# A change to a kernel

A Trainium2 kernel in raw Bass. Each change is traced through the code before it is run; then its result is given, and at the end why.

## The inputs

From the reference program:

~~~python
kernel_name = 'mk_macaron_d2_jaxref_r4_8c5c6d'
~~~

The reference program's inputs, by name, type and shape:

~~~text
L0_attn_x: float32 [8, 512, 256]
L0_attn_wq: float32 [256, 256]
L0_attn_wk: float32 [256, 256]
L0_attn_wv: float32 [256, 256]
L0_attn_in_proj_w: float32 [768, 256]
L0_attn_in_proj_b: float32 [768]
L0_attn_out_w: float32 [256, 256]
L0_attn_out_b: float32 [256]
L0_ffn_Wg: float32 [256, 8]
L0_ffn_W1: float32 [8, 256, 1024]
L0_ffn_b1: float32 [8, 1024]
L0_ffn_W2: float32 [8, 1024, 256]
L0_ffn_b2: float32 [8, 256]
L1_attn_w_q: float32 [16, 256, 64]
L1_attn_w_k: float32 [16, 256, 64]
L1_attn_w_v: float32 [16, 256, 64]
L1_attn_w_o: float32 [1024, 256]
L1_ffn_gate_w: float32 [16, 256]
L1_ffn_w1: float32 [16, 256, 128]
L1_ffn_w2: float32 [16, 128, 256]
L1_ffn_w3: float32 [16, 256, 128]
L1_ffn_ws1: float32 [256, 256]
L1_ffn_ws2: float32 [256, 256]
L1_ffn_ws3: float32 [256, 256]
~~~

## The kernel

This version passes the check below. Parts that the changes do not touch are left out, as marked.

~~~python
import concourse.bass as bass
from concourse import mybir
from contextlib import ExitStack
import numpy as np
F32 = mybir.dt.float32
F32R = mybir.dt.float32r
BF16 = mybir.dt.bfloat16
I32 = mybir.dt.int32
ALU = mybir.AluOpType
ACT = mybir.ActivationFunctionType
AX = mybir.AxisListType
ds = bass.ds
P = 128
TOK, D = 4096, 256
NT = TOK // P
KC = D // P
# ... lines 17 to 19 left out
BATCH, SEQ = 8, 512
# ... lines 21 to 26 left out
ROW = D + E0
C_ID, C_BLK, C_TRI, C_POW, C_IOTA, C_PART, C_TILE, C_END = 0, 128, 256, 384, 416, 544, 545, 577
# ... lines 29 to 49 left out
        last = dve.bn_stats(stats[:, t], xs[:, t])
# ... lines 51 to 67 left out
class Pools:
# ... lines 69 to 71 left out
        self.packs, self.at = 0, self.PACK
        ctx.enter_context(nc.cleanup_on_exit())
    def sb(self, name, shape, dt=F32):
        words = int(np.prod(shape[1:]))
        if words > self.SMALL or dt not in (F32, I32) or shape[0] != P:
            return self.ctx.enter_context(self.nc.sbuf_tensor(f"{self.tag}_{name}", shape, dt))
        if self.at + words > self.PACK:
            self.pack = self.ctx.enter_context(self.nc.sbuf_tensor(f"{self.tag}_small{self.packs}", [P, self.PACK], F32))
            self.packs, self.at = self.packs + 1, 0
        part = self.pack[:, self.at:self.at + words]
        self.at += words
        if dt != F32:
            part = part.bitcast(dt)
        dims = "abcd"[:len(shape) - 1]
        if len(dims) > 1:
            part = part.rearrange(f"p ({' '.join(dims)}) -> p {' '.join(dims)}", **dict(zip(dims, shape[1:])))
        return part
    def ps(self, name, shape, dt=F32):
        return self.ctx.enter_context(self.nc.psum_tensor(f"{self.tag}_{name}", shape, dt))
    def sem(self, name):
        return self.nc.alloc_semaphore(name=f"{self.tag}_{name}")
def ffn0_route(nc, tag, x_in, x_out, rows, wg, const, idx):
    with ExitStack() as ctx:
        pool = Pools(nc, ctx, tag)
        sb, ps, sem = pool.sb, pool.ps, pool.sem
# ... lines 97 to 144 left out
        ident = const[:, C_ID:C_ID + P]
        same_expert = const[:, C_BLK:C_BLK + P]
        before = const[:, C_TRI:C_TRI + P]
        block = ctx.enter_context(nc.Block())
# ... lines 149 to 195 left out
        def _(pe):
# ... lines 197 to 222 left out
            pe.transpose(sm[0:1, 0:P], top[:, 0:1], ident).then_inc(pe_done, 1)
# ... lines 224 to 231 left out
            pe.matmul(sm[:, 2:4], same_expert, tot2[:], start=True, stop=True, skip_group_check=True).then_inc(pe_done, 1)
# ... lines 233 to 338 left out
def ffn0_experts(nc, tag, rows, x_out, w1, b1, w2, b2, const, idx):
    with ExitStack() as ctx:
        pool = Pools(nc, ctx, tag)
        sb, ps, sem = pool.sb, pool.ps, pool.sem
# ... lines 343 to 357 left out
        t_ps = ps("t_ps", [P, 2, 512])
# ... lines 359 to 369 left out
        ident = const[:, C_ID:C_ID + P]
        block = ctx.enter_context(nc.Block())
# ... lines 372 to 420 left out
        def _(pe):
            def transposes(e):
                pe.wait_ge(gathered, (e + 1) * (16 * CC))
                for j in range(CC // 2):
                    if j >= 2:
                        pe.wait_ge(x_lo_done, e * (CC // 2) + (j - 1))
                    for c in range(2):
                        for k in range(KC):
                            last = pe.transpose(t_ps[:, j % 2, (k * 2 + c) * P:(k * 2 + c + 1) * P],
                                                xg[:, 2 * j + c, k * P:(k + 1) * P], ident)
                    last.then_inc(t_ready, 1)
            def up(e, b, n):
# ... lines 433 to 438 left out
                for k in range(KC):
                    cols = slice(g * GTOK, (g + 1) * GTOK)
# ... lines 441 to 443 left out
            def down(e, b, n):
# ... lines 445 to 448 left out
                for t in range(GT):
                    cols = slice(t * P, (t + 1) * P)
# ... lines 451 to 467 left out
        @block.scalar
        def _(act):
            def split_w(e, b, n):
# ... lines 471 to 474 left out
                cols = slice(n * WP, (n + 1) * WP)
                act.activation(w_hi[:, b, cols], raw[:, b, cols], ACT.Copy).then_inc(w_hi_done, 1)
            def split_x(e):
                for j in range(CC // 2):
                    act.wait_ge(t_ready, e * (CC // 2) + (j + 1))
                    act.activation(x_hi[:, :, j * 2 * P:(j + 1) * 2 * P], t_ps[:, j % 2].rearrange("p (k c) -> p k c", k=KC),
# ... lines 481 to 515 left out
        @block.vector
        def _(dve):
            def split_w(e, b, n):
                dve.wait_ge(w_hi_done, e * N + (n + 1))
                cols = slice(n * WP, (n + 1) * WP)
                dve.tensor_tensor(w_lo[:, b, cols], raw[:, b, cols], w_hi[:, b, cols].bitcast(F32), ALU.subtract).then_inc(w_lo_done, 1)
            def split_x(e, b):
                dve.wait_ge(gathered, (e + 1) * (16 * CC))
                dve.tensor_copy(gates[:, b], xg_gate(e, b)).then_inc(gates_done, 1)
                for j in range(CC // 2):
                    dve.wait_ge(x_hi_done, e * (CC // 2) + (j + 1))
                    cols = slice(j * 2 * P, (j + 1) * 2 * P)
                    dve.tensor_tensor(x_lo[:, :, cols], t_ps[:, j % 2].rearrange("p (k c) -> p k c", k=KC),
# ... lines 529 to 563 left out
def moe(nc, tag, x_in, x_out, gate_w, w1, w3, w2, const):
    with ExitStack() as ctx:
        pool = Pools(nc, ctx, tag)
        sb, ps, sem = pool.sb, pool.ps, pool.sem
# ... lines 568 to 596 left out
        ident = const[:, C_ID:C_ID + P]
        block = ctx.enter_context(nc.Block())
        t_ps = [h1_ps, h3_ps]
        lg_ps = o_ps[:].rearrange("p b t d -> p (b t d)")[:, 0:NT * E1].rearrange("p (t e) -> p t e", e=E1)
        def w_of(part, b, which, k):
            c = (which * KC + k) * INTER
            return part[:, b, c:c + INTER]
        def w2_of(part, b):
            return part[:, b, 2 * KC * INTER:UCOL]
        def loads_of(u, b):
            return 48 * (u // 2 + 1) if isinstance(u, int) else u * 24 + (24 if b else 48)
        @block.sync
        def _(sp):
            def weights(u, b):
                for n, w in enumerate((w1, w3)):
# ... lines 612 to 627 left out
        @block.tensor
        def _(pe):
            def transposes(g):
# ... lines 631 to 633 left out
                for t in range(GT):
                    for k in range(KC):
                        last = pe.transpose(t_ps[k][:, g % 2, t * P:(t + 1) * P], xn[:, g % 2, t, k * P:(k + 1) * P], ident)
# ... lines 637 to 651 left out
            def up(b, g, first):
# ... lines 653 to 656 left out
                for which, out in ((0, h1_ps), (1, h3_ps)):
                    for k in range(KC):
                        cols = slice(g * GTOK, (g + 1) * GTOK)
# ... lines 660 to 662 left out
            def down(b, g, first):
# ... lines 664 to 669 left out
                for t in range(GT):
                    cols = slice(t * P, (t + 1) * P)
# ... lines 672 to 687 left out
        @block.scalar
        def _(act):
# ... lines 690 to 697 left out
            for g in range(NG):
                act.wait_ge(t_ready, g + 1)
                cols = slice(g * GTOK, (g + 1) * GTOK)
                for k in range(KC):
                    last = act.activation(x_hi[:, k, cols], t_ps[k][:, g % 2], ACT.Copy)
# ... lines 703 to 727 left out
        @block.vector
        def _(dve):
# ... lines 730 to 745 left out
            for g in range(NG):
# ... lines 747 to 749 left out
                cols = slice(g * GTOK, (g + 1) * GTOK)
                for k in range(KC):
                    last = dve.tensor_tensor(x_lo[:, k, cols], t_ps[k][:, g % 2], x_hi[:, k, cols].bitcast(F32), ALU.subtract)
# ... lines 753 to 830 left out
H0, DK0 = 16, 16
QT = SEQ // P
QUADS = H0 // 4
STEPS = 2 * QT
LEAD = STEPS + 3
RINGS = 3
def attention0(nc, tag, x_in, x_out, wq, wk, wv, wqi, wki, wvi, b_in, b_row, wo, rope, mask, const):
    SCALE = DK0 ** -0.5
    with ExitStack() as ctx:
        pool = Pools(nc, ctx, tag)
        sb, ps, sem = pool.sb, pool.ps, pool.sem
        WC = KC * D
        NW = 7
        w_hi, w_lo = sb("w_hi", [P, NW, WC], F32R), sb("w_lo", [P, NW, WC], F32R)
        bias = sb("bias", [P, 2, KC])
        rows_b = sb("rows_b", [P, 2, D])
        cos, sin = sb("cos", [P, SEQ]), sb("sin", [P, SEQ])
        ident_b, mask_b = sb("ident_b", [P, P], BF16), sb("mask_b", [P, P], BF16)
        place_c = sb("place_c", [P, 8, P], F32R)
        xs, xn, x_res, y = (sb(n, [P, GT, D]) for n in ("xs", "xn", "x_res", "y"))
        stats = sb("stats", [P, GT, 6])
        mean, var, rstd, tmp = (sb(n, [P, GT]) for n in ("mean", "var", "rstd", "tmp"))
        half = sb("half", [P, GT], I32)
        x_hi, x_lo = sb("x_hi", [P, KC, SEQ], F32R), sb("x_lo", [P, KC, SEQ], F32R)
        turn = sb("turn", [P, 4, SEQ])
        r_f, r_hi, r_lo = sb("r_f", [P, KC, SEQ]), sb("r_hi", [P, KC, SEQ], F32R), sb("r_lo", [P, KC, SEQ], F32R)
        c_hi = [sb(f"{n}_hi", [P, 2, KC, SEQ], F32R) for n in "qk"]
        c_lo = [sb(f"{n}_lo", [P, 2, KC, SEQ], F32R) for n in "qk"]
        stacked = [sb(f"{n}_all", [P, QUADS, 2, SEQ], F32R) for n in "qk"]
        v = sb("v", [P, 2, QT, H0, 2 * DK0])
# ... lines 861 to 868 left out
        s_ps, t_ps, z_ps, m_ps = (ps(n, [P, banks, 512]) for n, banks in (("s_ps", 2), ("t_ps", 2), ("z_ps", 1), ("m_ps", RINGS)))
        w_in, c_in, wh_done, wl_done, c_done = sem("w_in"), sem("c_in"), sem("wh_done"), sem("wl_done"), sem("c_done")
# ... lines 871 to 873 left out
        m_ready, m_done = sem("m_ready"), [sem(f"m_done{n}") for n in range(RINGS)]
        r_f_ready, r_hi_done, r_lo_done, gp_own = sem("r_f_ready"), sem("r_hi_done"), sem("r_lo_done"), sem("gp_own")
        c_hi_done = [sem("q_hi_done"), sem("k_hi_done")]
        s_ready, mx_ready, nm_ready = sem("s_ready"), sem("mx_ready"), sem("nm_ready")
        st_ready, p_ready, pv_ready, zf_ready = (sem(n) for n in ("st_ready", "p_ready", "pv_ready", "zf_ready"))
        z_hi_done, stored = sem("z_hi_done"), sem("stored")
        xv = x_in.rearrange("(b t p) d -> b p t d", t=GT, p=P)
        ov = x_out.rearrange("(b t p) d -> b p t d", t=GT, p=P)
        ident = const[:, C_ID:C_ID + P]
        raw = pt[:].rearrange("p a b c d -> p (a b c d)")[:, 0:NW * WC].rearrange("p (n c) -> p n c", n=NW)
        given = turn[:].rearrange("p a b -> p (a b)")[:, 0:9 * P].rearrange("p (n c) -> p n c", n=9)
# ... lines 885 to 892 stand in the diff
                            ("k2", (13, 14)), ("v1", (15, 16)), ("v2", (21, 23))):
            for m, s in enumerate(steps):
# ... lines 895 to 902 stand in the diff
            return job[0] in ("x", "q1", "k1", "q2", "k2", "v1", "v2") or (job[0] in ("sq", "sk") and job[1] >= 2) or job == ("n", 3)
        LAST = [job for job in ORDER if not is_next(job)]
        assert len(ORDER) % RINGS == 0
        def use(job, b):
            if b is None:
                return BEFORE.index(job)
            if b == 0:
                return len(BEFORE) + FIRST.index(job)
            n = len(BEFORE) + len(FIRST) + (b - 1) * len(ORDER)
            if b < BATCH - 1:
                return n + ORDER.index(job)
            return n + (LAST.index(job) if b == BATCH - 1 else len(LAST) - len(ORDER) + AFTER.index(job))
# ... lines 915 to 925 left out
        def wait_made(eng, job, b):
            eng.wait_ge(m_ready, ready(job, b))
# ... lines 928 to 943 left out
        def jobs_at(s, first, last_one):
            return [job for job in JOBS[s] if not (first and job in AFTER) and not (last_one and is_next(job))]
        @block.sync
        def _(sp):
            sp.dma_start(xs[:], xv[0]).then_inc(xs_in, 16)
            for n, w in enumerate((wq, wk, wv, wqi, wki, wvi, wo)):
                sp.dma_start(raw[:, n].rearrange("p (k c) -> p k c", k=KC), w.rearrange("(k p) c -> p k c", p=P)).then_inc(w_in, 16)
            sp.dma_start(given, mask).then_inc(c_in, 16)
# ... lines 952 to 971 left out
        @block.tensor
        def _(pe):
            def take(job, b):
                if earlier(uses_before(job, b)):
                    pe.wait_ge(m_done[bank(job, b)], uses_before(job, b))
                return m_ps[:, bank(job, b)]
            def do(job, b, buf):
# ... lines 979 to 992 stand in the diff
                    for qt in range(QT):
                        last = pe.transpose(out[:, qt * P:(qt + 1) * P], nm_wide[:, qt].bitcast(F32), ident)
                elif kind == "zt":
                    pe.wait_ge(zf_ready, b * QUADS + m)
                    out = take(job, b)
                    for qt in range(QT):
                        last = pe.transpose(out[:, qt * P:(qt + 1) * P], zf[:, (m + 1) % 2, qt * P:(qt + 1) * P], ident)
                elif kind == "zT":
                    if m == 0:
                        wait_taken(pe, ("zt", 0), b)
                    out = take(job, b)
                    for t in range(2):
                        for k in range(KC):
                            c = (t * KC + k) * P
                            last = pe.transpose(out[:, c:c + P], z[:, 2 * m + t, k * P:(k + 1) * P], ident)
                elif kind == "o":
                    wait_taken(pe, ("zT", m), b)
                    out = take(job, b)
# ... lines 1011 to 1015 left out
                elif kind == "x":
                    if m == 0:
                        pe.wait_ge(xn_ready, batch + 1)
                    out = take(job, b)
                    for t in range(GT):
                        last = pe.transpose(out[:, t * P:(t + 1) * P], xn[:, t, m * P:(m + 1) * P], ident)
                elif kind == "v2":
                    if m == 0:
                        pe.wait_ge(r_lo_done, batch * 3 + 3)
                    out = take(job, b)
                    for t in range(2):
                        cols = slice((2 * m + t) * P, (2 * m + t + 1) * P)
# ... lines 1028 to 1030 left out
                else:
                    n = "qkv".index(kind[0])
# ... lines 1033 to 1037 left out
                    out = take(job, b)
                    for k in range(KC):
                        c = k * D + m * P
                        last = mm3(pe, out, w_hi[:, w, c:c + P], w_lo[:, w, c:c + P], hi[:, k], lo[:, k], k == 0, k == KC - 1)
                last.then_inc(m_ready, 1)
# ... lines 1043 to 1056 stand in the diff
                    pe.wait_ge(p_ready, unit)
                kt, a = j // 2, j % 2
                width = SEQ - kt * P
                for h in range(2):
                    rows = slice(64 * h, 64 * h + 64)
# ... lines 1062 to 1072 stand in the diff
                if kt == 0 and earlier(quad):
                    pe.wait_ge(zf_ready, quad)
                for g in range(4):
                    last = pe.matmul(z_ps[32 * g:32 * g + 32, 0, kt * P:SEQ], v[:, buf, kt, 4 * o + g],
                                     pt[:, kt % 2, g // 2, g % 2, 0:SEQ - kt * P], start=(kt == 0), stop=(kt == QT - 1),
                                     skip_group_check=True)
                last.then_inc(pv_ready, 1)
            def batch(b, buf, first, last_one):
# ... lines 1081 to 1088 stand in the diff
                        if not (last_one and ahead >= QUADS * STEPS):
                            if ahead % STEPS < 2:
                                for kind in ("sq", "sk"):
                                    wait_taken(pe, (kind, o, ahead % STEPS), b)
                            scores(quad * STEPS + (j + LEAD), ahead // STEPS % QUADS, ahead % STEPS)
                        shifted(quad * STEPS + j, o, j)
                        if j % 2 and j >= 3:
# ... lines 1096 to 1101 stand in the diff
            pe.wait_ge(c_done, 3)
            for job in BEFORE[:-1]:
                if job == ("q2", 0):
                    pe.wait_ge(wl_done, 3)
                do(job, None, 0)
            for unit in range(LEAD):
                if unit % STEPS < 2:
                    for kind in ("sq", "sk"):
                        wait_taken(pe, (kind, 2 + unit // STEPS, unit % STEPS), None)
                scores(unit, unit // STEPS, unit % STEPS)
            do(("n", 3), None, 0)
            wait_taken(pe, ("n", 3), None)
            for m in range(2):
                wait_taken(pe, ("v2", m), None)
            over_batches(pe, batch)
            values(BATCH * QUADS - 1, QUADS - 1, QT - 1, 1)
            for job in AFTER:
                do(job, BATCH, 0)
        @block.scalar
        def _(act):
            def copy(out, in_, done, **more):
                act.activation(out, in_, ACT.Copy, **more).then_inc(done, 1)
            def exp(quad, o, j):
                kt, a = j // 2, j % 2
                act.wait_ge(st_ready, quad * STEPS + (j + 1))
# ... lines 1127 to 1130 left out
                act.activation(pt[:, kt % 2, a, :, 0:width], t_ps[:, :, 0:width], ACT.Exp).then_inc(p_ready, 1)
            def high(kind, batch, b):
                n = batch * 3 + "qkv".index(kind)
                act.wait_ge(r_f_ready, n + 1)
                if kind == "q":
                    if b is not None:
                        wait_made(act, ("v2", 1), None if isinstance(b, int) and b == 0 else b - 1)
                else:
                    wait_made(act, ("q2" if kind == "k" else "k2", 1), b)
                copy(r_hi[:], r_f[:], r_hi_done)
            def do(job, b, buf):
                kind, m = job[0], job[1]
                if kind in ("sq", "sk"):
                    wait_made(act, job, b)
                    if b is not None and not (isinstance(b, int) and b * QUADS + m < 2):
                        act.wait_ge(st_ready, b * (QUADS * STEPS) + (m - 1) * STEPS)
                    copy(stacked["qk".index(kind[1])][:, (m + 2) % QUADS, job[2]], m_ps[:, bank(job, b)], m_done[bank(job, b)])
                elif kind == "n":
                    wait_made(act, job, b)
                    if b is not None and not (isinstance(b, int) and b * QUADS + m < 1):
                        act.wait_ge(st_ready, b * (QUADS * STEPS) + m * STEPS)
                    copy(nm_rows[:, (m + 1) % 2], m_ps[:, bank(job, b)], m_done[bank(job, b)])
                elif kind == "zT":
                    wait_made(act, job, b)
                    if not isinstance(b, int) or b > 1:
                        wait_made(act, ("o", 1), b - 1)
                    copy(z_hi[:, m], m_ps[:, bank(job, b)], z_hi_done)
                elif kind == "x":
                    wait_made(act, job, b)
                    if b is not None:
                        wait_made(act, ("v1", 1), None if isinstance(b, int) and b == 0 else b - 1)
                    copy(x_hi[:, m], m_ps[:, bank(job, b)], x_hi_done)
                elif kind in ("q2", "k2"):
                    n = "qk".index(kind[0])
                    wait_made(act, job, b)
                    if b is not None and (not isinstance(b, int) or b > 0):
                        wait_made(act, ("zt", 2), b - 1)
                    act.activation(c_hi[n][:, buf, m], m_ps[:, bank(job, b)], ACT.Identity,
                                   bias=bias[:, n, m:m + 1]).then_inc(c_hi_done[n], 1)
            def values_out(quad, o, b):
# ... lines 1171 to 1173 left out
                        wait_made(act, ("zt", o - 2), b)
                elif not isinstance(b, int) or b > 0:
                    wait_made(act, ("zt", o + 2), b - 1)
                copy(zf[:, (o + 1) % 2], z_ps[:, 0], zf_ready)
            def batch(b, buf, first, last_one):
# ... lines 1179 to 1189 stand in the diff
                                    high(kind, b + 1, b)
            act.wait_ge(c_in, 80)
            copy(ident_b[:], ident, c_done)
            copy(mask_b[:], given[:, 0], c_done)
            copy(place_c[:], given[:, 1:9], c_done)
            act.wait_ge(w_in, 16 * NW)
            copy(w_hi[:, 0:3], raw[:, 0:3], wh_done)
            copy(w_hi[:, 3], raw[:, 3], wh_done, scale=SCALE)
            copy(w_hi[:, 4:NW], raw[:, 4:NW], wh_done)
            for job in BEFORE[:-1]:
                if job == ("q2", 0):
                    act.wait_ge(bias_ready, 1)
                    high("q", 0, None)
                if job == ("k2", 0):
                    high("k", 0, None)
                if job == ("v2", 0):
                    high("v", 0, None)
                do(job, None, 0)
            do(("n", 3), None, 0)
            over_batches(act, batch)
            values_out(BATCH * QUADS - 1, 0, BATCH)
            for job in AFTER:
                do(job, BATCH, 0)
        @block.gpsimd
        def _(gp):
            def rotate(kind, batch, b):
                n = batch * 3 + "qkv".index(kind)
# ... lines 1217 to 1221 left out
                gp.tensor_tensor(r_f[:, 0], turn[:, 0], turn[:, 1], ALU.add).then_inc(gp_own, 1)
                gp.tensor_tensor(r_f[:, 1], turn[:, 2], turn[:, 3], ALU.subtract).then_inc(r_f_ready, 1)
            def low(kind, batch, b):
                n = batch * 3 + "qkv".index(kind)
                gp.wait_ge(r_hi_done, n + 1)
                gp.tensor_tensor(r_lo[:], r_f[:], r_hi[:].bitcast(F32), ALU.subtract).then_inc(r_lo_done, 1)
            def batch(b, buf, first, last_one):
                if not last_one:
# ... lines 1230 to 1238 left out
        @block.vector
        def _(dve):
# ... lines 1241 to 1273 left out
            def next_norm(s, b):
# ... lines 1275 to 1280 left out
                    better_root()
                if s == 22:
                    better_root()
                    better_root()
                if s == 24:
                    normalise(0, 2, b)
# ... lines 1287 to 1293 stand in the diff
                dve.tensor_reduce(nm[:, o % 2, qt, 2 * a:2 * a + 2], s_ps[:, :, 0:(qt + 1) * P], AX.X, ALU.max,
                                  negate=True).then_inc(mx_ready, 1)
            def maxima_out(quad, par, b, before):
                dve.wait_ge(mx_ready, quad * STEPS + STEPS)
                if before is not None:
# ... lines 1299 to 1303 left out
            def do(job, b, buf):
# ... lines 1305 to 1309 left out
                elif kind in ("q1", "k1", "v1"):
                    n = batch * 3 + "qkv".index(kind[0])
# ... lines 1312 to 1314 left out
                    dve.tensor_tensor(turn[:, 2 * m], m_ps[:, bank(job, b)], cos[:], ALU.mult)
                    dve.tensor_tensor(turn[:, 3 - 2 * m], m_ps[:, bank(job, b)], sin[:], ALU.mult).then_inc(m_done[bank(job, b)], 1)
                elif kind in ("q2", "k2"):
                    n = "qk".index(kind[0])
                    dve.wait_ge(c_hi_done[n], batch * 2 + (m + 1))
                    dve.scalar_tensor_tensor(c_lo[n][:, buf, m], m_ps[:, bank(job, b)], bias[:, n, m:m + 1],
                                             c_hi[n][:, buf, m].bitcast(F32), ALU.add, ALU.subtract).then_inc(m_done[bank(job, b)], 1)
                elif kind == "v2":
                    wait_made(dve, job, b)
                    if b is not None and earlier(b):
                        dve.wait_ge(pv_ready, b * (QUADS * QT))
                    row = rows_b[:, 0].rearrange("p (o h i) -> p o h i", o=1, i=DK0).to_broadcast([P, 2, H0, DK0])
                    dve.tensor_tensor(v[:, buf, 2 * m:2 * m + 2, :, 0:DK0],
                                      m_ps[:, bank(job, b)].rearrange("p (t h i) -> p t h i", t=2, i=DK0), row,
                                      ALU.add).then_inc(m_done[bank(job, b)], 1)
                elif kind == "zt":
# ... lines 1331 to 1335 left out
                    st.link(dve.reciprocal(inv[:, m % 2], each[:, :, :, DK0]))
                    c = (m - 1) % QUADS * 4 * DK0
                    dve.tensor_tensor(z[:, :, c:c + 4 * DK0].rearrange("p t (g i) -> p t g i", g=4), each[:, :, :, 0:DK0],
                                      inv[:, m % 2].unsqueeze(3).to_broadcast([P, QT, 4, DK0]), ALU.mult).then_inc(m_done[bank(job, b)], 1)
# ... lines 1340 to 1342 left out
                elif kind == "o":
# ... lines 1344 to 1347 left out
                    rows = slice(2 * m, 2 * m + 2)
                    dve.tensor_tensor(y[:, rows], m_ps[:, bank(job, b)].rearrange("p (t d) -> p t d", t=2), x_res[:, rows],
                                      ALU.add).then_inc(m_done[bank(job, b)], 1)
            def batch(b, buf, first, last_one):
                for o in range(QUADS):
# ... lines 1353 to 1366 stand in the diff
            dve.memset(v[:, :, :, :, DK0:DK0 + 1], 1.0)
            dve.memset(nm_wide[:].bitcast(F32), 0.0)
            tile_stats(0)
            moments()
            first_root()
# ... lines 1372 to 1381 left out
            dve.wait_ge(c_done, 3)
            dve.wait_ge(bias_ready, 1)
            for job in BEFORE:
                do(job, None, 0)
# ... lines 1386 to 1392 left out
            for unit in range(LEAD):
                maximum(unit, unit // STEPS, unit // STEPS, unit % STEPS)
                if unit == STEPS - 1:
# ... lines 1396 to 1408 left out
            for job in AFTER:
                do(job, BATCH, 0)
H1, DK1 = 16, 64
PAIRS = H1 // 2
def attention1(nc, tag, x_in, x_out, wq, wk, wv, wo, const):
    SCALE = DK1 ** -0.5
    with ExitStack() as ctx:
        pool = Pools(nc, ctx, tag)
        sb, ps, sem = pool.sb, pool.ps, pool.sem
# ... lines 1418 to 1429 left out
        sums, inv = sb("sums", [P, 2, 2 * QT]), sb("inv", [P, 2, 2 * QT])
# ... lines 1431 to 1435 left out
        s_ps, t_ps, z_ps, m_ps = (ps(n, [P, banks, 512]) for n, banks in (("s_ps", 4), ("t_ps", 2), ("z_ps", 1), ("m_ps", 1)))
# ... lines 1437 to 1440 left out
        m_ready, m_done = sem("m_ready"), sem("m_done")
# ... lines 1442 to 1448 left out
        ident = const[:, C_ID:C_ID + P]
        raw = pt[:].rearrange("p a b c d -> p (a b c d)").rearrange("p (n c) -> p n c", n=4)
        block = ctx.enter_context(nc.Block())
        def job_at(pr, s):
            if s < 2:
                return "qk"[s], (pr + 1) % PAIRS
# ... lines 1455 to 1461 left out
        ORDER = []
        for pr in range(PAIRS):
            for s in range(QT):
                if (pr, s) == (2, 0):
                    ORDER.append("o1")
                if job_at(pr, s):
                    ORDER.append((pr, s))
                if (pr, s) == (1, 3):
                    ORDER.append("o0")
        BEFORE = ["x0", "x1", "q", "k", "v0", "v1"]
        def number(place, b):
            if b is None:
                return BEFORE.index(place)
            if isinstance(b, int) and b == BATCH:
                return len(BEFORE) + BATCH * len(ORDER) - 2 - len(BEFORE) + ("o0", "o1").index(place)
            at = ORDER.index(place)
            if isinstance(b, int) and b == 0:
                return len(BEFORE) + at - sum(ORDER.index(o) < at for o in ("o0", "o1"))
            return b * len(ORDER) + (len(BEFORE) + at - 2)
        def skipped(pr, s, last_one):
            return last_one and (pr == 7 or (pr == 6 and s >= 2))
        def bank_of(s):
            return (s % 2) * 2
        @block.sync
        def _(sp):
            views = [w.rearrange("(k p) c -> p k c", p=P) for w in (wq, wk, wv, wo)]
            sp.dma_start(xs[:], xv[0]).then_inc(xs_in, 16)
            for n, view in enumerate(views):
# ... lines 1490 to 1500 left out
        @block.tensor
        def _(pe):
            def take(place, b):
                n = number(place, b)
                if not isinstance(n, int) or n > 0:
                    pe.wait_ge(m_done, n)
            def turn_x(k, place, b, batch):
                if k == 0:
                    pe.wait_ge(xn_ready, batch + 1)
                take(place, b)
                for t in range(GT):
                    last = pe.transpose(m_ps[:, t * P:(t + 1) * P], xn[:, t, k * P:(k + 1) * P], ident)
                last.then_inc(m_ready, 1)
            def project(kind, pr, place, b):
                which = "qk".index(kind)
                take(place, b)
# ... lines 1517 to 1520 left out
                last.then_inc(m_ready, 1)
            def project_v(hf, t, place, b):
                take(place, b)
# ... lines 1524 to 1527 left out
                last.then_inc(m_ready, 1)
            def scores(pair, s, buf):
# ... lines 1530 to 1532 left out
                cols, bank = slice(s * P, (s + 1) * P), bank_of(s)
                passes = ((q_hi, k_hi), (q_hi, k_lo), (q_lo, k_hi))
                for n, (q, k) in enumerate(passes):
                    for h in range(2):
                        rows = slice(h * DK1, (h + 1) * DK1)
                        last = pe.matmul(s_ps[:, bank + h], q[rows, buf, cols], k[rows, buf], start=(n == 0), stop=(n == 2),
                                         skip_group_check=True)
                last.then_inc(s_ready, 1)
            def turn_p(pair, s):
                g = pair * QT + s
                for h in range(2):
# ... lines 1544 to 1548 left out
                    for kt in range(QT):
                        last = pe.transpose(t_ps[:, h, kt * P:(kt + 1) * P], prob[:, bank_of(s) + h, kt * P:(kt + 1) * P], ident)
                    last.then_inc(t_ready, 1)
            def spread_sums(pair, buf, more=1):
                pe.wait_ge(wide_ready, pair + 1)
                pe.wait_ge(pt_act, pair * QT + (QT + more))
                for qt in range(QT):
                    last = pe.transpose(t_ps[:, 0, qt * P:(qt + 1) * P], wide[:, buf, qt].rearrange("p h c -> p (h c)"), ident)
                last.then_inc(r_ready, 1)
            def values(pair, kt, pr, buf):
# ... lines 1559 to 1563 left out
                for h in range(2):
                    rows = slice(h * DK1, (h + 1) * DK1)
                    c = (pr % 4) * P + h * DK1
                    last = pe.matmul(z_ps[rows, 0], v[:, pr // 4, kt, c:c + DK1], pt[:, buf, h, kt], start=(kt == 0),
                                     stop=(kt == QT - 1), skip_group_check=True)
                if kt == QT - 1:
                    last.then_inc(pv_ready, 1)
            def outputs(hf, b):
                pe.wait_ge(z_lo_done, b * PAIRS)
                take(f"o{hf}", b)
                for t in range(2):
                    cols = slice((hf * 2 + t) * P, (hf * 2 + t + 1) * P)
# ... lines 1576 to 1578 left out
                last.then_inc(m_ready, 1)
            def job(pr, s, b):
                kind, at = job_at(pr, s)
                if kind == "x":
                    turn_x(at, (pr, s), b, b + 1)
                elif kind == "v":
                    project_v(*at, (pr, s), b)
                else:
                    project(kind, at, (pr, s), b)
            def batch(b, first, last_one):
                for pr in range(PAIRS):
                    pair, buf = b * PAIRS + pr, pr % 2
                    has_next = not (last_one and pr == PAIRS - 1)
                    has_prev = not (first and pr == 0)
                    for s in range(QT):
                        has_job = job_at(pr, s) and not skipped(pr, s, last_one)
# ... lines 1595 to 1636 left out
        @block.scalar
        def _(act):
            def copy(out, in_, done, scale=1.0):
                act.activation(out, in_, ACT.Copy, scale=scale).then_inc(done, 1)
            def exp(pair, s, buf):
# ... lines 1642 to 1645 left out
                for h in range(2):
                    at = bank_of(s) + h
                    if not isinstance(g, int) or g >= 2:
                        act.wait_ge(t_ready, g * 2 + (h - 3))
                    act.activation(prob[:, at], s_ps[:, at], ACT.Exp, bias=nmx[:, at:at + 1],
                                   accum_out=sums[:, buf, h * QT + s:h * QT + s + 1]).then_inc(p_ready, 1)
            def evac(pair, s, buf):
# ... lines 1653 to 1656 left out
                copy(pt[:, buf, 0, :, s * P:(s + 1) * P], t_ps[:, 0].rearrange("p (k q) -> p k q", k=QT), pt_act)
            def job(kind, at, buf, n, batch):
                act.wait_ge(m_ready, n + 1)
                if kind == "x":
                    copy(x_hi[:, at], m_ps, x_hi_done)
                elif kind == "q":
                    copy(q_hi[:, buf], m_ps, q_hi_done, SCALE)
                elif kind == "k":
                    copy(k_hi[:, buf], m_ps, k_hi_done)
                else:
                    used = batch * PAIRS - PAIRS // 2 * (1 - at[0])
                    if not isinstance(used, int) or used > 0:
                        act.wait_ge(pv_ready, used)
                    copy(v[:, at[0], at[1]], m_ps, m_done)
            def sums_out(pair):
# ... lines 1672 to 1674 left out
                copy(rt[:], t_ps[:, 0], rt_done)
            def z_hi_part(pair, c):
                act.wait_ge(zf_ready, pair + 1)
                copy(z_hi[:, c], zf[:], z_hi_done)
            def batch(b, first, last_one):
                for pr in range(PAIRS):
                    pair, buf = b * PAIRS + pr, pr % 2
                    has_next = not (last_one and pr == PAIRS - 1)
                    for s in range(QT):
                        late = (pr, s) == (2, 0) and not first
                        has_job = job_at(pr, s) and not skipped(pr, s, last_one)
                        if s == 1 and not (first and pr == 0):
                            sums_out(pair - 1)
                        if s == 1 and not (first and pr <= 1):
                            if pr == 2 and not first:
                                act.wait_ge(m_ready, number("o1", b) + 1)
                            z_hi_part(pair - 2, (pr - 2) % PAIRS)
                        if has_job and not late:
                            kind, at = job_at(pr, s)
                            job(kind, at, 1 - buf, number((pr, s), b), b + 1 if pr == 7 else b)
# ... lines 1695 to 1701 left out
            for n in range(4):
                act.wait_ge(w_in[n], 16)
                copy(w_hi[n][:], raw[:, n], wh_done)
# ... lines 1705 to 1723 left out
        @block.gpsimd
# ... lines 1725 to 1741 left out
        @block.vector
        def _(dve):
            st = Steps(dve, own)
            def maximum(pair, s):
                dve.wait_ge(s_ready, pair * QT + (s + 1))
                at = bank_of(s)
                dve.tensor_reduce(nmx[:, at:at + 2], s_ps[:, at:at + 2], AX.X, ALU.max, negate=True).then_inc(mx_ready, 1)
            def evac(pair, s, buf):
# ... lines 1750 to 1752 left out
                dve.tensor_copy(pt[:, buf, 1, :, s * P:(s + 1) * P], t_ps[:, 1].rearrange("p (k q) -> p k q", k=QT)).then_inc(pt_dve, 1)
# ... lines 1754 to 1797 left out
            def job(kind, at, buf, pair, batch):
                if kind == "x":
                    dve.wait_ge(x_hi_done, batch * KC + (at + 1))
                    lo(x_lo[:, at], m_ps, x_hi[:, at], m_done)
# ... lines 1802 to 1820 left out
            def residual(hf, b):
                dve.wait_ge(m_ready, number(f"o{hf}", b) + 1)
# ... lines 1823 to 1825 left out
                rows = slice(hf * 2, hf * 2 + 2)
                last = dve.tensor_tensor(y[:, rows], m_ps.rearrange("p (t d) -> p t d", t=2), x_sum[:, rows], ALU.add)
                last.then_inc(m_done, 1)
            def batch(b, first, last_one):
                for pr in range(PAIRS):
                    pair, buf = b * PAIRS + pr, pr % 2
                    has_next = not (last_one and pr == PAIRS - 1)
                    for s in range(QT):
                        late = (pr, s) == (2, 0) and not first
                        has_job = job_at(pr, s) and not skipped(pr, s, last_one)
# ... lines 1836 to 1849 left out
                        if not last_one:
# ... lines 1851 to 1888 left out
def program(nc, x, wg, w1, b1, w2, b2, wq, wk, wv, wqi, wki, wvi, b_in, b_row, wo, rope, mask,
            gate, m1, m3, m2, aq, ak, av, ao, constants, out):
    hold = [nc.dram_tensor(f"x{n}_dram", (TOK, D), F32, kind="Internal").ap() for n in range(2)]
    rows = nc.dram_tensor("rows_dram", (TOK, ROW), F32, kind="Internal").ap()
    with ExitStack() as ctx:
        const = ctx.enter_context(nc.sbuf_tensor("const", [P, C_END], F32))
        const_in = ctx.enter_context(nc.semaphore("const_in"))
        with nc.Block() as block:
            @block.sync
# ... lines 1898 to 1900 left out
        def ffn0(tag, x_in, x_out):
            with ExitStack() as held:
                idx = held.enter_context(nc.sbuf_tensor(f"{tag}_idx", [P, E0, CC], I32))
                ffn0_route(nc, tag + "r", x_in, x_out, rows, wg, const, idx)
                ffn0_experts(nc, tag + "e", rows, x_out, w1, b1, w2, b2, const, idx)
# ... lines 1906 to 1911 left out
def constants_array():
    c = np.zeros((P, C_END), np.float32)
    p = np.arange(P)
    c[:, C_ID:C_ID + P] = np.eye(P)
    c[:, C_BLK:C_BLK + P] = p[:, None] // SEG == p // SEG
    c[:, C_TRI:C_TRI + P] = (p[:, None] // SEG == p // SEG) & (p[:, None] < p)
    c[:, C_POW:C_POW + C_IOTA - C_POW] = 0.5 ** np.arange(C_IOTA - C_POW)
    c[:, C_IOTA:C_IOTA + P] = p
    c[:, C_PART] = p
    c[:, C_TILE:C_END] = np.arange(C_END - C_TILE)
    return c
def rotation_tables():
    theta = (10000.0 ** (-2.0 * (np.arange(D // 2) - 1.0) / D)).astype(np.float32)
    angle = np.arange(SEQ, dtype=np.float32)[:, None] * theta[None]
    return np.stack([np.cos(angle).T, np.sin(angle).T]).astype(np.float32)
def mask_array():
    p = np.arange(P)
    m = np.zeros((P, 9, P), np.float32)
    m[:, 0] = np.where(p[None] > p[:, None], -1e30, 0.0)
    to = p % 32 // DK0 * 64 + p % DK0
    for n, blocks in enumerate(((0, 1), (2,), (0, 2), (1,))):
        for block in blocks:
            m[p, 1 + n, to + block * DK0] = 1.0
    for h in range(4):
        for first in (0, 64):
            m[first + h, 5 + h] = m[first + 4 + h, 5 + h] = 1.0
    return m
def kernel(L0_attn_x, L0_attn_wq, L0_attn_wk, L0_attn_wv, L0_attn_in_proj_w, L0_attn_in_proj_b, L0_attn_out_w,
           L0_attn_out_b, L0_ffn_Wg, L0_ffn_W1, L0_ffn_b1, L0_ffn_W2, L0_ffn_b2, L1_attn_w_q, L1_attn_w_k,
           L1_attn_w_v, L1_attn_w_o, L1_ffn_gate_w, L1_ffn_w1, L1_ffn_w2, L1_ffn_w3, L1_ffn_ws1, L1_ffn_ws2,
           L1_ffn_ws3):
    import concourse.bacc as bacc
    from concourse.bass_utils import run_bass_kernel_spmd
    a = np.asarray
    perm = np.concatenate([np.arange(0, D, 2), np.arange(1, D, 2)])
    in_w, in_b = a(L0_attn_in_proj_w), a(L0_attn_in_proj_b)
    heads = lambda w: a(w).transpose(1, 0, 2).reshape(D, -1)
    both = lambda w, s: np.concatenate([a(w), a(s).reshape(D, 2, P).transpose(1, 0, 2)])
    arrays = {
# ... lines 1951 to 1963 left out
        "b_row": np.stack([in_b[2 * D:], a(L0_attn_out_b)]),
# ... lines 1965 to 1968 left out
        "m1": both(L1_ffn_w1, L1_ffn_ws1),
        "m3": both(L1_ffn_w3, L1_ffn_ws3),
        "m2": np.concatenate([a(L1_ffn_w2), a(L1_ffn_ws2).reshape(2, P, D)]),
# ... lines 1972 to 1978 left out
    given = {f"{name}_dram": np.ascontiguousarray(array) for name, array in arrays.items()}
# ... lines 1980 to 1982 left out
    result = run_bass_kernel_spmd(nc, [given], core_ids=[0])
    return result.results[0]["out_dram"].reshape(BATCH, SEQ, D)
~~~

## The check

Each version is built for the chip and then run in the instruction-level simulator with its race detector on. The run must end, and the outputs must be finite and agree with the reference within bounds. A version can fail by a data race, a semaphore race, a deadlock, NaN or inf, wrong values, a read of memory that it has not written, or a refusal by the build. The simulator fills memory that was never written with NaN and refuses most reads of bytes that still belong to an earlier tile.

## Change 1, to the kernel above

~~~diff
--- before.py
+++ after.py
@@ -885,8 +885,8 @@
         block = ctx.enter_context(nc.Block())
         JOBS = [[] for _ in range(QUADS * STEPS)]
         for o in range(QUADS):
-            for j, kind in enumerate(("sq", "sk", "sq", "sk")):
-                JOBS[o * STEPS + j].append((kind, o, j // 2))
+            for j, kind in ((0, "sq"), (2, "sk")):
+                JOBS[o * STEPS + j] += [(kind, o, 0), (kind, o, 1)]
             JOBS[o * STEPS + 4].append(("zt", o))
             JOBS[o * STEPS + 6].append(("n", o))
         for kind, steps in (("x", (0, 1)), ("q1", (3, 4)), ("k1", (5, 6)), ("zT", (7, 8)), ("q2", (9, 10)), ("o", (11, 12)),
@@ -895,8 +895,8 @@
                 JOBS[s].append((kind, m))
         ORDER = [job for jobs in JOBS for job in jobs]
         BEFORE = [(kind, m) for kind in ("x", "q1", "k1", "q2", "v1", "k2") for m in range(2)]
-        BEFORE += [(kind, 2, a) for a in range(2) for kind in ("sq", "sk")] + [("v2", 0), ("v2", 1)]
-        BEFORE += [(kind, 3, a) for a in range(2) for kind in ("sq", "sk")] + [("n", 3)]
+        BEFORE += [(kind, 2, a) for kind in ("sq", "sk") for a in range(2)] + [("v2", 0), ("v2", 1)]
+        BEFORE += [(kind, 3, a) for kind in ("sq", "sk") for a in range(2)] + [("n", 3)]
         AFTER = [("zt", 0)] + [(kind, m) for kind in ("zT", "o") for m in range(2)]
         FIRST = [job for job in ORDER if job not in AFTER]
         def is_next(job):
@@ -979,14 +979,20 @@
                 kind, m = job[0], job[1]
                 batch = 0 if b is None else b + 1
                 if kind in ("sq", "sk"):
-                    if m == 2 and job[2] == 0 and kind == "sq":
+                    if job[2] == 1:
+                        return
+                    if m == 2 and kind == "sq":
                         wait_all_taken(pe, [(which, half_) for which in ("q2", "k2") for half_ in range(2)], b, job)
-                    n, pair = "qk".index(kind[1]), (m + 2) % QUADS * 2 + job[2]
-                    rows, at = slice(pair % 4 * 32, pair % 4 * 32 + 32), pair // 4
-                    held = buf if m >= 2 else 1 - buf
-                    out = take(job, b)
-                    pe.matmul(out, place_c[rows, 2 * n], c_hi[n][rows, held, at], start=True, stop=False, skip_group_check=True)
-                    last = pe.matmul(out, place_c[rows, 2 * n + 1], c_lo[n][rows, held, at], start=False, stop=True, skip_group_check=True)
+                    n, held = "qk".index(kind[1]), buf if m >= 2 else 1 - buf
+                    both = [(take((kind, m, a), b), (m + 2) % QUADS * 2 + a) for a in range(2)]
+                    for part, compact in enumerate((c_hi[n], c_lo[n])):
+                        for out, pair in both:
+                            rows, at = slice(pair % 4 * 32, pair % 4 * 32 + 32), pair // 4
+                            last = pe.matmul(out, place_c[rows, 2 * n + part], compact[rows, held, at], start=(part == 0),
+                                             stop=(part == 1), skip_group_check=True)
+                            if part:
+                                last.then_inc(m_ready, 1)
+                    return
                 elif kind == "n":
                     pe.wait_ge(nm_ready, b * QUADS + (m + 2) if b is not None else 1)
                     out = take(job, b)
@@ -1043,14 +1049,16 @@
             def scores(unit, o, j):
                 if earlier(unit):
                     pe.wait_ge(mx_ready, unit)
-                qt, a = j // 2, j % 2
+                qt, a = QT - 1 - j // 2, j % 2
                 kw = (qt + 1) * P
                 for h in range(2):
                     rows = slice(64 * h, 64 * h + 64)
                     pe.matmul(s_ps[:, h, 0:kw], stacked[0][rows, o, a, kw - P:kw], stacked[1][rows, o, a, 0:kw], start=True,
                               stop=False, skip_group_check=True)
-                for h in range(2):
-                    last = pe.matmul(s_ps[:, h, kw - P:kw], ident_b[:], mask_b[:], start=False, stop=True, skip_group_check=True)
+                for n, h in ((0, 0), (1, 1), (1, 0), (0, 1)):
+                    rows = slice(64 * n, 64 * n + 64)
+                    last = pe.matmul(s_ps[:, h, kw - P:kw], ident_b[rows], mask_b[rows], start=False, stop=(n != h),
+                                     skip_group_check=True)
                 last.then_inc(s_ready, 1)
             def shifted(unit, o, j):
                 if earlier(unit):
@@ -1062,11 +1070,12 @@
                     pe.matmul(t_ps[:, h, 0:width], stacked[1][rows, o, a, kt * P:(kt + 1) * P], stacked[0][rows, o, a, kt * P:SEQ],
                               start=True, stop=False, skip_group_check=True)
                 for h in range(2):
-                    rows = slice(64 * h, 64 * h + 32)
+                    rows = slice(64 * h, 64 * h + 64)
                     pe.matmul(t_ps[:, h, 0:width], place_c[rows, 4 + 2 * a + h], nm_rows[rows, o % 2, kt * P:SEQ], start=False,
                               stop=False, skip_group_check=True)
-                for h in range(2):
-                    last = pe.matmul(t_ps[:, h, 0:P], mask_b[:], ident_b[:], start=False, stop=True, skip_group_check=True)
+                for n, h in ((0, 0), (1, 1), (1, 0), (0, 1)):
+                    rows = slice(64 * n, 64 * n + 64)
+                    last = pe.matmul(t_ps[:, h, 0:P], mask_b[rows], ident_b[rows], start=False, stop=(n != h), skip_group_check=True)
                 last.then_inc(st_ready, 1)
             def values(quad, o, kt, buf):
                 pe.wait_ge(p_ready, quad * STEPS + (2 * kt + 2))
@@ -1081,8 +1090,6 @@
                 for o in range(QUADS):
                     quad = b * QUADS + o
                     for j in range(STEPS):
-                        for job in jobs_at(o * STEPS + j, first, last_one):
-                            do(job, b, 1 - buf)
                         if o * STEPS + j in (25, 26) and not last_one:
                             wait_taken(pe, ("v2", o * STEPS + j - 25), b)
                         ahead = o * STEPS + j + LEAD
@@ -1096,6 +1103,8 @@
                             values(quad, o, (j - 3) // 2, buf)
                         if j == 1 and not (first and o == 0):
                             values(quad - 1, (o - 1) % QUADS, QT - 1, buf if o else 1 - buf)
+                        for job in jobs_at(o * STEPS + j, first, last_one):
+                            do(job, b, 1 - buf)
                     if not (last_one and o == QUADS - 1):
                         wait_taken(pe, ("n", o), b)
             pe.wait_ge(wl_done, 1)
@@ -1179,11 +1188,11 @@
                 for o in range(QUADS):
                     quad = b * QUADS + o
                     for j in range(STEPS):
-                        for job in jobs_at(o * STEPS + j, first, last_one):
-                            do(job, b, 1 - buf)
                         exp(quad, o, j)
                         if j == 1 and not (first and o == 0):
                             values_out(quad - 1, o, b)
+                        for job in jobs_at(o * STEPS + j, first, last_one):
+                            do(job, b, 1 - buf)
                         if not last_one:
                             for kind, at in (("q", 7), ("k", 11), ("v", 19)):
                                 if o * STEPS + j == at:
@@ -1287,7 +1296,7 @@
                 if s == 25:
                     normalise(2, GT, b)
             def maximum(unit, quad, o, j):
-                qt, a = j // 2, j % 2
+                qt, a = QT - 1 - j // 2, j % 2
                 dve.wait_ge(s_ready, unit + 1)
                 if j == 0 and (not isinstance(quad, int) or quad >= 2):
                     dve.wait_ge(nm_ready, quad - 1)
@@ -1353,14 +1362,14 @@
                     quad = b * QUADS + o
                     for j in range(STEPS):
                         s = o * STEPS + j
-                        for job in jobs_at(s, first, last_one):
-                            do(job, b, 1 - buf)
                         ahead = s + LEAD
                         if not (last_one and ahead >= QUADS * STEPS):
                             maximum(quad * STEPS + (j + LEAD), quad + (j + LEAD) // STEPS, ahead // STEPS, ahead % STEPS)
                             if ahead % STEPS == STEPS - 1:
                                 before = (("n", o - 1), b) if o else (("n", 3), None if isinstance(b, int) and b == 0 else b - 1)
                                 maxima_out(quad + 1, (o + 1) % 2, b, before)
+                        for job in jobs_at(s, first, last_one):
+                            do(job, b, 1 - buf)
                         if not last_one:
                             next_norm(s, b)
             st.link(dve.memset(v[:], 0.0))
~~~

### Trace

**1. The hunks, in order.**
- JOBS: `("sq", o, 0)` and `("sq", o, 1)` both go to step 8o, and both `sk` jobs to 8o+2. Formerly they were spread over 8o..8o+3.
- BEFORE: the same regrouping for m=2 and m=3. This changes `m_ready` numbers and m_ps banks.
- PE `do` for `sq`/`sk`: the a=0 call issues both halves, two m_ps banks and two `m_ready` increments; the a=1 call returns.
- `scores`: qt reversed; the mask matmuls on s_ps are cut into 64-row halves.
- `shifted`: `nm_rows` and `place_c` are read over 64 rows; the mask on t_ps is cut in halves.
- PE, Activation and Vector `batch`: jobs move behind scores/shifted/values, exp/values_out, and maximum/maxima_out.
- `maximum`: qt reversed.

**2. Numbering of jobs.** Does ORDER still agree between PE and its consumers? Each quad still has four placement jobs, one `zt` and one `n`, so `len(ORDER) % RINGS` is unchanged. In JOBS[0] the order is sq(0,0), sq(0,1), x(0). PE issues the part-1 matmuls for a=0, then a=1, each with `then_inc(m_ready, 1)`. The two increments fall on adjacent numbers i and i+1. The same adjacency holds in BEFORE, FIRST and LAST; for LAST, `is_next` takes both halves by `job[1] >= 2`. The returning a=1 call skips the final `last.then_inc`, and the a=0 call returns before it too, so nothing is counted twice.

**3. Taking two banks at once.** Can `take` of i+1 wait on something not yet issued? With three rings it needs job i-2 taken, and `take` of i needs i-3. Both were issued earlier. Banks of i and i+1 differ. The bodies of `uses_before`, `bank` and `wait_all_taken` are left out; the latter still runs before either take, for m==2 only, and q2/k2 stand at steps 9, 10, 13, 14 against sq(2) at 16.

**4. Placement matmuls.** For m=0, the pairs are 4 and 5: rows 0:32 and 32:64, at=1. Part 0 writes bank A then B with start=True; part 1 adds to A then B. Each bank is written from only one row tile, so alternating does not mix tiles in a bank. No `start` falls between A's two parts within A.

**5. Stacked operands.** Scores for slot o+2 begin at ahead=8o+16, which is s=8o+5. `wait_taken` covers a=0 there and a=1 at j=6. The jobs were issued at j=0 and j=2. On overwrite, Activation waits `st_ready` >= 32b+(m-1)*8: at b=1, m=0 that is 24, all of quads 0..2, so slot 2's shifted reads are over. Its scores precede them in the PE stream. Both sides are covered. In the prologue, units 0, 1, 8, 9 wait for m=2 and m=3, and unit 10 follows.

**6. Reversed qt.** At j=0, PE writes s_ps columns 0:512 of both banks; Vector reads 0:512 with qt=3 and stores nm at qt=3. At j=7 both use qt=0, a=1, width 128. The unit's read is released through `mx_ready`. `if j == 0` still guards the first nm write of a quad, and `maxima_out` waits for all eight. The maps agree.

**7. Masks in halves.** Each bank receives n=0 and n=1: identity rows 0:64 plus 64:128 reproduce the mask exactly. Stop is set on (1,0) and (0,1), the last for each bank. The target columns were already written under start=True.

Do two row tiles write one bank together? The sequence is tile0→bank0, tile1→bank1, tile1→bank0, tile0→bank1. The PSUM page of the Trainium skill warns that writes from different row tiles into one bank × quadrant collide if simultaneous. The third matmul uses the rows of the second, so it must follow the second through those rows. The second started no earlier than the first and has the same 128 columns; the skill's TensorE page states that matmuls start and end in program order. The first has therefore finished streaming before the third begins. The fourth starts after the third, hence after the second. The interleave keeps the tiles apart, though by timing and not a semaphore; this is the thinnest margin.

**8. Wider nm_rows.** Are rows 32:64 and 96:128 written? `copy(nm_rows[:, (m + 1) % 2], m_ps[...])` fills all 128 partitions, from full transposes of `nm_wide`, which `dve.memset(nm_wide[:].bitcast(F32), 0.0)` clears. `place_c[rows, 4 + 2 * a + h]` in those rows is 0: in these slices `mask_array` sets only first+h and first+4+h, for first 0 and 64. The sum gains finite zeros. The copy waits for `st_ready` of the previous quad, which covers the wider read.

**9. Moved jobs, possible cycles.** At step s, PE scores need maximum s-1, which Vector now does before jobs s-1. PE shifted needs exp s-1, done by Activation before jobs s-1. Exp s needs shifted s and maximum s needs scores s, both before PE's jobs s. Takes in jobs s reach only earlier jobs, consumed after maximum s or exp s, which PE has already fed. No edge points forward.

`values_out` at j=1 needs PE values(quad-1, 3), now before jobs j=1; its `zt` waits refer to step 8(o-2)+4 or the previous batch. `zt` at j=4 needs `zf_ready` from j=1. `n` at j=6 needs `nm_ready` quad+2, produced at Vector j=4 (ahead%8=7). The closing `wait_taken(("n", o))` is met by Activation's jobs at j=6.

High q at Activation step 7 precedes q2 at PE step 9. High k at 11 waits for q2(1) from PE step 10. High v at 19 precedes v2 at 21. In the last batch, the final maxima_out is at s=20, and n(2) at 22 uses it.

**10. Other reuse.** The compact buffers read by sq/sk of m=0, 1 are now last read at step 10; their rewrite in the next batch waits for `zt` 2 at step 20. v2 at 21 and 23 is taken before 25 and 26. Exp's pt waits are left out, but values at j=1, 3, 5, 7 keep their places relative to shifted. The x, zT and o jobs keep their order among themselves.

**11. Weighing.** No fault appears in counts, lifetimes, values or wait cycles. The riskiest new access is the second row tile's write into a bank just written by the first; the order `((0, 0), (1, 1), (1, 0), (0, 1))` keeps it behind a matmul of its own rows. The forecast is a pass, with residual doubt about a PSUM conflict and the unseen bank helpers.

Verdict before the run: it passes the check (chance of passing: 84 in 100).

### Result

The version failed with a data race.

~~~text
PsumBankConflict: PSUM bank conflict (core 0): PE WRITE(b_s_ps) and the earlier PE WRITE(b_s_ps) both use PSUM bank 0, partitions 0-31, and nothing orders them: the earlier instruction is PE instruction #2949 and engine PE is only synchronized with PE instructions through #2941. PSUM collision: two Tensor Engine matmuls from different row tiles (stationary operands at SBUF partitions 0 and 64, tiling mode 64x128) write the same PSUM bank quadrant (partitions 0-127 and 0-127) without ordering. The PE array runs different row tiles of one tiling mode concurrently; on trn2 this is NRT error 1004 (PSUM_COLLISION) at 4 or more fp32 columns per matmul and silently wrong sums at 1-2 columns.
Prior Instruction I-4377 :  PE Matmult out=[dt.float32@b_s_ps_set+384:[[1024, 128], [1, 128]]] in=[dt.bfloat16@b_mask_b_set:[[128, 64], [1, 128]], dt.bfloat16@b_ident_b_set:[[128, 64], [1, 128]]] start_tensor_calc=False stop_tensor_calc=False tile_size=(64, 128) tile_position=(0, 0) 
Current Instruction I-4379 :  PE Matmult out=[dt.float32@b_s_ps_set+384:[[1024, 128], [1, 128]]] in=[dt.bfloat16@b_mask_b_set+8192:[[128, 64], [1, 128]], dt.bfloat16@b_ident_b_set+8192:[[128, 64], [1, 128]]] start_tensor_calc=False stop_tensor_calc=True tile_size=(64, 128) tile_position=(64, 0) 
~~~

## Trying a fix

The message names two PE writes at `b_s_ps_set+384`, 128 columns of bank 0. In `scores`, j=0 gives qt=3 and `kw - P` = 384. I-4377 is pair (0, 0), tile position (0, 0); I-4379 is (1, 0), position (64, 0), with stop set. Only I-4378, (1, 1), stands between, and nothing waits. Step 7 took finished streaming for ordering: the first matmul still drains into PSUM, and starting behind I-4378 on its own rows does not wait for that drain. The split of the mask rows set this off; bank 1 gets (1, 1) and (0, 1) likewise, and `shifted` repeats it on `t_ps`. Each bank needs all 128 mask rows from one tile. One full-row matmul per bank supplies that; keeping halves would need a counted PE semaphore for every unit.

~~~diff
--- before.py
+++ after.py
@@ -1056,8 +1056,6 @@
                     pe.matmul(s_ps[:, h, 0:kw], stacked[0][rows, o, a, kw - P:kw], stacked[1][rows, o, a, 0:kw], start=True,
                               stop=False, skip_group_check=True)
-                for n, h in ((0, 0), (1, 1), (1, 0), (0, 1)):
-                    rows = slice(64 * n, 64 * n + 64)
-                    last = pe.matmul(s_ps[:, h, kw - P:kw], ident_b[rows], mask_b[rows], start=False, stop=(n != h),
-                                     skip_group_check=True)
+                for h in range(2):
+                    last = pe.matmul(s_ps[:, h, kw - P:kw], ident_b[:], mask_b[:], start=False, stop=True, skip_group_check=True)
                 last.then_inc(s_ready, 1)
             def shifted(unit, o, j):
@@ -1074,7 +1072,6 @@
                     pe.matmul(t_ps[:, h, 0:width], place_c[rows, 4 + 2 * a + h], nm_rows[rows, o % 2, kt * P:SEQ], start=False,
                               stop=False, skip_group_check=True)
-                for n, h in ((0, 0), (1, 1), (1, 0), (0, 1)):
-                    rows = slice(64 * n, 64 * n + 64)
-                    last = pe.matmul(t_ps[:, h, 0:P], mask_b[rows], ident_b[rows], start=False, stop=(n != h), skip_group_check=True)
+                for h in range(2):
+                    last = pe.matmul(t_ps[:, h, 0:P], mask_b[:], ident_b[:], start=False, stop=True, skip_group_check=True)
                 last.then_inc(st_ready, 1)
             def values(quad, o, kt, buf):
~~~

The mask matmuls again take all 128 rows, as in the passing kernel, so no second 64-row tile writes a bank in `scores` or `shifted`. The score and `nm_rows` matmuls keep row tile h on bank h. `s_ready` and `st_ready` still rise once per unit. The regrouped `sq`/`sk` jobs, reversed qt and moved jobs stay; a fault there, hidden behind this early one, or in a left-out bank helper is the remaining risk, and a modest one. Chance of passing: 88 in 100.

The patched version passed the check.

The pass confirms that no unordered same-bank writes from two row tiles are reported; the patched version was not run on a chip. It cures the fault and gives up the cut of the masks into halves. "keeping halves would need a counted PE semaphore for every unit" is false: storing both halves in each row tile's partitions pairs tile h with bank h. No run tested the `t_ps` hunk alone.

## Why change 1 failed

The PSUM page of the Trainium skill decides the case: different row tiles may not write one bank at the same time, and software must order them. Before the change, the mask matmuls read `ident_b[:]` and `mask_b[:]` over all rows, and the score matmuls kept each row tile to its own bank. Whether this interleave overlaps on a chip was not run; the measured penalty for an overlap is error 1004.

The trace in hindsight. Step 7 found the exact pair and the right rule, then closed it wrongly. In-order starts, equal lengths and the shared rows of the second and third matmuls were taken as an ordering of the first against the third. The sentence on the fourth matmul is true but not enough: starting after the second, which writes the same bank from the other row tile, does not show that the second has finished. "The interleave keeps the tiles apart" therefore does not follow.

The step itself admitted "by timing and not a semaphore", which was the finding. Writing out row tile and bank for the four pairs, 0→0, 64→1, 64→0, 0→1, shows two tiles per bank without a wait. Step 4 had applied the right test to the placement matmuls, "Each bank is written from only one row tile", and that test would have failed here. Step 11 ranked the place as riskiest but still forecast a pass.

To carry over. When matmuls read row tiles, as where a full-height one is cut into halves, list the row tile and the PSUM bank of each: two row tiles of one tiling mode writing one bank × quadrant need a real ordering, such as a semaphore wait, and interleaving them with other matmuls is not accepted as one.
